# A change to a kernel

A Trainium2 kernel in raw Bass. Each change is traced through the code before it is run; then its result is given, and at the end why.

## The inputs

The reference program's inputs, by name, type and shape:

~~~text
x: float32 [8, 128, 256]
ctx_512: float32 [8, 128, 64]
L0_attn_Wq: float32 [256, 256]
L0_attn_bq: float32 [256]
L0_attn_Wk: float32 [256, 256]
L0_attn_bk: float32 [256]
L0_attn_Wv: float32 [256, 256]
L0_attn_bv: float32 [256]
L0_attn_Wo: float32 [256, 256]
L0_attn_bo: float32 [256]
L0_ffn_gate_w: float32 [8, 256]
L0_ffn_W: float32 [256, 256]
L0_ffn_atoms: float32 [64, 2048]
L0_ffn_expert_atom_weights: float32 [8, 64]
L0_ffn_importance: float32 [8, 2048]
L0_ffn_mask_idx: int32 [2048]
L1_attn_Wq: float32 [256, 256]
L1_attn_Wk: float32 [64, 256]
L1_attn_Wv: float32 [64, 256]
L1_attn_Wo: float32 [256, 256]
L1_xattn_Wq: float32 [256, 256]
L1_xattn_Wkv_expand: float32 [512, 64]
L1_xattn_Wout: float32 [256, 256]
L1_ffn_gate_w: float32 [256, 32]
L1_ffn_w_gate: float32 [32, 256, 176]
L1_ffn_w_up: float32 [32, 256, 176]
L1_ffn_w_down: float32 [32, 176, 256]
L1_ffn_sw_gate: float32 [256, 352]
L1_ffn_sw_up: float32 [256, 352]
L1_ffn_sw_down: float32 [352, 256]
~~~

## The kernel

This version passes the check below. Parts that the changes do not touch are left out, as marked.

~~~python
from contextlib import ExitStack
import numpy as np
import concourse.bass as bass
from concourse import mybir
F32 = mybir.dt.float32
F32R = mybir.dt.float32r
BF16 = mybir.dt.bfloat16
I32 = mybir.dt.int32
U32 = mybir.dt.uint32
ALU = mybir.AluOpType
ACT = mybir.ActivationFunctionType
AX = mybir.AxisListType
B, S, D = 8, 128, 256
KT = D // 128
# ... lines 15 to 19 left out
MASKED = -1e30
E0, ATOMS, NS = 8, 64, 2048
E1, TOP, MI = 32, 6, 176
# ... lines 23 to 28 stand in the diff
        self.name, self.causal, self.scale = name, causal, scale
        self.wide = wide
        self.own_kv, self.project, self.rope, self.bias, self.out = own_kv, project, rope, bias, out
        self.quads = 4 if wide else 8
        self.blocks = 16 if wide else 8
        self.kv_heads = 16 if wide else 8
        self.d = 16 if wide else 8
        self.kcols = 4 if wide else 1
        self.rows = self.quads * (self.d + 1)
    def values(self, vaug):
        step = self.kv_heads // self.quads * self.rows
# ... lines 40 to 51 left out
def wait_apart(T, eng, sem, value):
    eng.wait_ge(sem, value)
    eng.sem_inc(T.passed, 1)
class Stage:
    def __init__(self, nc, prefix):
        self.nc, self.prefix, self.sems = nc, prefix, []
    def sem(self, name):
        self.sems.append(self.nc.alloc_semaphore(f"{self.prefix}_{name}"))
        return self.sems[-1]
    def __enter__(self):
        return self
    def __exit__(self, *failed):
        if not failed[0]:
            self.nc.clear_and_free_semaphores(self.sems)
            self.nc.all_engine_barrier()
def attention(nc, cfg, T):
# ... lines 68 to 70 left out
    with Stage(nc, cfg.name) as stage, ExitStack() as ctx:
        sem = stage.sem
        loaded = [sem("loaded0"), sem("loaded1")]
        xt_done = sem("xt_done")
        xt_copied = sem("xt_copied")
# ... lines 76 to 112 left out
        block = ctx.enter_context(nc.Block())
        PA, PB, M, PV = T.PA, T.PB, T.M, T.PV
        SB, STB = T.SB, T.STB
# ... lines 116 to 573 left out
class Memory:
    def __init__(self, nc, start, end):
        self.nc, self.at, self.end = nc, start, end
    def __call__(self, name, shape, dt=F32):
        size = int(np.prod(shape[1:])) * (2 if dt == BF16 else 4)
        size = (size + 31) // 32 * 32
        assert self.at + size <= self.end, f"{name} does not fit: {self.at + size} > {self.end}"
        t = self.nc.alloc_sbuf_tensor_at(name, list(shape), dt, offset=self.at)
        self.at += size
        return t
# ... lines 584 to 589 left out
def broadcast(v):
    return v.rearrange("(a n) -> a n", a=1).broadcast_to([128, v.shape[0]])
def load_first(nc, a, T):
    loads = [(T.x_all[:], a["x"].rearrange("b p c -> p b c")), (T.ident[:], a["ident"]),
# ... lines 594 to 597 left out
             (T.b_v[:], broadcast(a["L0_attn_bv"])), (T.b_o[:], broadcast(a["L0_attn_bo"])),
             (T.a1_wqkv[:, :, 0:256], ktiles(a["L1_attn_Wq"])), (T.a1_wqkv[:, :, 256:320], ktiles(a["L1_attn_Wk"])),
             (T.a1_wqkv[:, :, 320:384], ktiles(a["L1_attn_Wv"])), (T.a1_wo[:], ktiles(a["L1_attn_Wo"])),
# ... lines 601 to 607 stand in the diff
        @block.sync
        def _(sp):
            for dst, src in loads:
                sp.dma_start(dst, src).then_inc(loaded, 16)
        @block.gpsimd
        def _(pool):
            pool.memset(T.wd[64:128, UNITS - LOW:, :, :].rearrange("p u j n -> p (u j n)"), 0.0).then_inc(T.low_cleared, 1)
        @block.scalar
        def _(act):
            act.wait_ge(T.low_cleared, 1)
            T.low_count = load_units(a, T, range(LOW), act, T.low_loaded)
        @block.vector
        def _(dve):
            dve.memset(T.nm[:].bitcast(F32), 0.0)
# ... lines 622 to 627 stand in the diff
def ones_beside_v(nc, cfg, T):
    with Stage(nc, cfg.name + "v") as stage, ExitStack() as ctx:
        cleared = stage.sem("cleared")
        block = ctx.enter_context(nc.Block())
        @block.vector
        def _(dve):
            for par in range(2):
                dve.memset(T.vaug[par][:], 0.0).then_inc(cleared, 1)
            for par in range(2):
                dve.wait_ge(cleared, par + 1)
                dve.memset(cfg.values(T.vaug[par])[..., cfg.d:cfg.d + 1], 1.0)
def sparse_experts(nc, a, T, F, banks):
    ST = NS // 128
    with Stage(nc, "m") as stage, ExitStack() as ctx:
        sem = stage.sem
        loaded = sem("loaded")
# ... lines 644 to 650 left out
        placed = sem("placed")
        back = sem("back")
        block = ctx.enter_context(nc.Block())
        table = F.table
        bank_t, bank_d, bank_c = banks[0], banks[1], banks[2]
        @block.sync
        def _(sp):
            for dst, src in ((F.eaw[:], a["L0_ffn_expert_atom_weights"]), (F.atoms[:], a["L0_ffn_atoms"]),
                             (F.imp[:], a["importance"]), (F.idx_row[:], broadcast(a["L0_ffn_mask_idx"])),
                             (F.idx_col[:], a["mask_idx_columns"])):
                sp.dma_start(dst, src).then_inc(loaded, 16)
            sp.wait_ge(cleared, 1)
# ... lines 663 to 670 left out
        def _(eng):
            eng.wait_ge(v, 1)
            eng.activation(F.eaw[:], F.eaw[:], ACT.Exp, bias=F.eawmax[:], accum_out=F.eawsum[:]).then_inc(act, 1)
            eng.activation(F.imp[:], F.imp[:], ACT.Exp, scale=-1.0).then_inc(act, 1)
# ... lines 675 to 738 left out
        def _(pool):
            pool.wait_ge(v, 19)
            pool.wait_ge(zeroed, 16 * KT)
            for t in range(ST):
                if t:
                    pool.wait_ge(placed, 16 * t)
                pool.indirect_dma_start(table[:, :], bass.IndirectOffsetOnAxis(ap=F.pos[:, t:t + 1], axis=0),
                                        F.sum8[:, t, :], None).then_inc(placed, 16)
def ffn0(nc, T, F, banks):
    STEPS = 12
    with Stage(nc, "f0") as stage, ExitStack() as ctx:
        sem = stage.sem
        loaded = [sem("loaded0"), sem("loaded1")]
        xt_done = sem("xt_done")
        xt_copied = sem("xt_copied")
# ... lines 754 to 758 left out
        step = sem("step")
# ... lines 760 to 762 left out
        block = ctx.enter_context(nc.Block())
        pairs, base, tr = banks[0:4], banks[4], banks[5]
        @block.sync
        def _(sp):
            def load(t, par):
                sp.dma_start(F.xs[par][:], flat(T.x_all, t)).then_inc(loaded[par], 16)
            load(0, 0)
            load(1, 1)
            with sp.Fori(0, B // 2 - 1) as i:
                for par in range(2):
                    sp.wait_ge(xt_done, i * 2 + (par + 1))
                    load(i * 2 + (par + 2), par)
# ... lines 775 to 804 left out
        def _(act):
            with act.Fori(0, B // 2) as i:
                for par in range(2):
                    t = i * 2 + par
                    act.wait_ge(xt_done, t + 1)
                    act.activation(F.xT[par][:], tr[:, 0:256], ACT.Copy).then_inc(xt_copied, 1)
                    act.wait_ge(step, t * STEPS + 3)
                    act.activation(F.wexp[:], F.wdiff[:], ACT.Exp).then_inc(weight_exp, 1)
        @block.gpsimd
        def _(pool):
            with pool.Fori(0, B) as t:
                pool.wait_ge(var_done, t + 1)
                pool.tensor_tensor(T.rstd[:], T.vare[:], T.half[:], ALU.pow).then_inc(rstd_done, 1)
        @block.vector
        def _(dve):
            with dve.Fori(0, B) as t:
# ... lines 821 to 833 left out
                dve.tensor_scalar(F.p1[:], F.wexp[:], 1.0, None, ALU.add).then_inc(step, 1)
                after(6)
                dve.reciprocal(F.p0[:], F.p1[:]).then_inc(step, 1)
                after(7)
                dve.tensor_tensor(F.p1[:], F.p0[:], F.wexp[:], ALU.mult).then_inc(step, 1)
                dve.tensor_scalar(F.rw[:], T.iota[:, 0:E0], F.topf[:, 0:1], F.p0[:], ALU.is_equal, ALU.mult).then_inc(step, 1)
                after(9)
                dve.tensor_scalar(F.rw1[:], T.iota[:, 0:E0], F.topf[:, 1:2], F.p1[:], ALU.is_equal, ALU.mult).then_inc(step, 1)
                after(10)
                dve.tensor_tensor(F.rw[:], F.rw[:], F.rw1[:], ALU.add).then_inc(step, 1)
                dve.tensor_tensor(F.acc[:, 0, :], base[:, 0:256], x, ALU.add).then_inc(base_used, 1)
                dve.wait_ge(base_used, t + 1)
                after(11)
                for e in range(E0):
# ... lines 848 to 851 left out
                    dve.scalar_tensor_tensor(F.acc[:, (e + 1) % 2, :], pairs[e // 2][:, (e % 2) * 256:(e % 2 + 1) * 256],
                                                   F.rw[:, e:e + 1], F.acc[:, e % 2, :], ALU.mult, ALU.add).then_inc(added, 1)
                acc = F.acc[:, 0, :]
                dve.wait_ge(added, (t + 1) * E0)
                dve.bn_stats(T.stats[:], acc).then_inc(stat, 1)
# ... lines 857 to 859 left out
                dve.tensor_scalar(T.vare[:], T.mv[:, 1:2], EPS, None, ALU.add).then_inc(var_done, 1)
                dve.wait_ge(rstd_done, t + 1)
                dve.tensor_scalar(x, acc, T.mv[:, 0:1], T.rstd[:], ALU.subtract, ALU.mult).then_inc(step, 1)
def route(nc, a, T, G, banks):
    with Stage(nc, "r") as stage, ExitStack() as ctx:
        sem = stage.sem
        xt_done = sem("xt_done")
        xt_copied = sem("xt_copied")
# ... lines 868 to 882 stand in the diff
                if t >= 2:
                    pe.wait_ge(xt_copied, t - 1)
                for j in range(KT):
                    last = pe.transpose(tr[t % 2][:, j * 128:(j + 1) * 128], T.x_all[:, t, j * 128:(j + 1) * 128], T.ident[:])
                last.then_inc(xt_done, 1)
            for t in range(B):
                pe.wait_ge(xt_copied, t + 1)
                for j in range(KT):
# ... lines 891 to 896 stand in the diff
                act.wait_ge(xt_done, t + 1)
# ... lines 898 to 903 stand in the diff
            def then(ins):
                nonlocal done
# ... lines 906 to 911 stand in the diff
            grouped_scores = G.score[:].rearrange("p (t g e) -> p t g e", t=B, g=GROUPS)
            then(dve.tensor_reduce(G.gmax[:], grouped_scores, AX.X, ALU.max))
            this = G.gmax[:].unsqueeze(3).broadcast_to([128, B, GROUPS, GROUPS])
# ... lines 915 to 917 left out
            lower = T.lower[:].rearrange("p (g h) -> p g h", g=GROUPS).unsqueeze(1).broadcast_to([128, B, GROUPS, GROUPS])
# ... lines 919 to 923 left out
            masked = G.masked[:].rearrange("p (t g e) -> p t g e", t=B, g=GROUPS)
            then(dve.tensor_scalar(G.masked[:], G.score[:], 1.0, None, ALU.add))
            then(dve.tensor_tensor(masked, masked, allowed, ALU.mult))
            then(dve.tensor_scalar(G.masked[:], G.masked[:], -1.0, None, ALU.add))
            for t in range(B):
# ... lines 929 to 1090 stand in the diff
def store(nc, T, out):
    with ExitStack() as c2:
        st = c2.enter_context(nc.semaphore("st"))
        block = c2.enter_context(nc.Block())
        @block.sync
        def _(sp):
            sp.wait_ge(T.low_loaded, T.low_count)
            sp.dma_start(out.rearrange("b p c -> p b c"), T.x_all[:]).then_inc(st, 16)
            sp.wait_ge(st, 16)
STAGES = ("a0", "x0", "f0", "a1", "x1", "f1")
def decoder(nc, a, out):
    with ExitStack() as ctx:
        T, F, G = Tensors(), Tensors(), Tensors()
        banks = [ctx.enter_context(nc.psum_tensor(f"bank{i}", [128, 512], F32)) for i in range(8)]
        T.SB, T.STB, T.PV, T.PA, T.PB, T.M = banks[0:2], banks[2:4], banks[4], banks[5], banks[6], banks[7]
        start = (nc.sbuf_base + 31) // 32 * 32
        end = nc.sbuf_usable_end // 32 * 32
        weights = UNITS * (2 * KT * MI + 2 * D) * 4
        keep = Memory(nc, start, end - weights)
        units = Memory(nc, end - weights, end)
        T.wgu = units("wgu", [128, UNITS, KT, 2 * MI])
        middle = units.at
        T.wd = units("wd", [128, UNITS, 2, D])
        T.x_all = keep("x_all", [128, B, D])
        T.ident = keep("ident", [128, 128])
# ... lines 1116 to 1142 stand in the diff
        T.mask_qk, T.mask_kq = early("mask_qk", [128, 512], BF16), early("mask_kq", [128, 512], BF16)
        T.b_qk, T.b_v, T.b_o = early("b_qk", [128, 512]), early("b_v", [128, 256]), early("b_o", [128, 256])
        T.a0_wqk, T.a0_wv, T.a0_wo = early("a0_wqk", [128, KT, 512]), early("a0_wv", [128, KT, 256]), early("a0_wo", [128, KT, 256])
        T.a1_wqkv, T.a1_wo = early("a1_wqkv", [128, KT, 384]), early("a1_wo", [128, KT, 256])
        T.x1_wq, T.x1_wkv, T.x1_wo = early("x1_wq", [128, KT, 256]), early("x1_wkv", [CTX, 512]), early("x1_wo", [128, KT, 256])
        T.wo = {"a0": T.a0_wo, "a1": T.a1_wo, "x1": T.x1_wo}
        T.f0_wg = early("f0_wg", [128, KT, 264])
        T.nm, T.nmf = at("nm", [128, 4, 128], F32R), at("nmf", [128, 4, 8])
        ff = Memory(nc, at.at, shared_end)
        T.kb1, T.kb2 = ([at(f"{n}_{i}", [128, 16, 128], F32R) for i in range(2)] for n in ("kb1", "kb2"))
        T.q1, T.q2 = ([at(f"{n}_{i}", [128, 4, 128], F32R) for i in range(2)] for n in ("q1", "q2"))
        T.qs, T.ks1, T.ks2 = at("qs", [128, 4, 128], F32R), at("ks1", [128, 4, 128], F32R), at("ks2", [128, 4, 64], F32R)
        T.pt = [at(f"pt{i}", [128, 512]) for i in range(2)]
        T.xs = [at(f"xs{i}", [128, D]) for i in range(2)]
        T.cs = [at(f"cs{i}", [128, CTX]) for i in range(2)]
        T.vaug = [at(f"vaug{i}", [128, 4 * (4 * 68 + 17)]) for i in range(2)]
        T.pvs = at("pvs", [128, 512])
        T.xT, T.qk = at("xT", [128, 384]), at("qk", [128, 512])
        T.att, T.atT, T.rec, T.res, T.xb = at("att", [128, D]), at("atT", [128, D]), at("rec", [128, 32]), at("res", [128, D]), at("xb", [128, D])
        T.rope_a, T.rope_b = at("rope_a", [128, 320]), at("rope_b", [128, 320])
        T.ctx_tiles = a["ctx_512"]
        ST = NS // 128
        F.table = nc.dram_tensor("sparse_table", [D * D, E0], F32).ap()
# ... lines 1166 to 1177 left out
        F.xT = [own(f"f_xT{i}", [128, D]) for i in range(2)]
        F.acc = own("f_acc", [128, 2, D])
        F.logit, F.top, F.topi, F.topf = own("f_logit", [128, 8]), own("f_top", [128, 8]), own("f_topi", [128, 8], U32), own("f_topf", [128, 8])
        F.wdiff, F.wexp, F.p0, F.p1 = (own(n, [128, 1]) for n in ("f_wdiff", "f_wexp", "f_p0", "f_p1"))
        F.rw, F.rw1 = own("f_rw", [128, 8]), own("f_rw1", [128, 8])
        T.passed, T.low_loaded, T.low_cleared, T.high_loaded, T.high_cleared = (
            ctx.enter_context(nc.semaphore(n)) for n in ("passed", "low_loaded", "low_cleared", "high_loaded", "high_cleared"))
# ... lines 1185 to 1196 left out
            attention(nc, ATTN1, T)
        if "x1" in STAGES:
            ones_beside_v(nc, CROSS1, T)
# ... lines 1200 to 1206 stand in the diff
    q, k = np.arange(128)[:, None], np.arange(128)[None, :]
    masks = np.concatenate([np.where(k > q, MASKED, 0.0), np.where(q > k, MASKED, 0.0)], 1).astype(np.float32)
    row = np.arange(128)[:, None] % 64
# ... lines 1210 to 1217 left out
    cos, sin = np.cos(ang), np.sin(ang)
    rope = np.concatenate([cos, cos, -sin, sin], 1).astype(np.float32)
# ... lines 1220 to 1225 stand in the diff
              "L1_xattn_Wq", "L1_xattn_Wkv_expand", "L1_xattn_Wout", "L0_ffn_W", "L0_ffn_gate_w")
def layout(inputs):
# ... lines 1228 to 1245 left out
~~~

## The check

Each version is built for the chip and then run in the instruction-level simulator with its race detector on. The run must end, and the outputs must be finite and agree with the reference within bounds. A version can fail by a data race, a semaphore race, a deadlock, NaN or inf, wrong values, a read of memory that it has not written, or a refusal by the build. The simulator fills memory that was never written with NaN and refuses most reads of bytes that still belong to an earlier tile. The race detector takes semaphore waits and drains, with what follows from them, as order. Queue order serves between TensorE's matmuls and transposes, except in the row-tile case below; on another engine it does not order a compute instruction's write after an earlier compute instruction's read, whatever the distance. It also counts as data races, when nothing orders them, two engines on one PSUM bank and 32-partition quadrant, reads included; two matmuls from different row tiles of one tiling mode into one bank and quadrant; and two Pool instructions in which different Q7 cores both read or both write the same 16 partitions, the cores being counted from each operand's start partition. A wait on an engine's compute instruction covers its earlier compute instructions. Most reads of SBUF or PSUM bytes last written under another tensor's name are refused, padding included.

## Change 1, to the kernel above

~~~diff
--- before.py
+++ after.py
@@ -23,6 +23,10 @@
 GROUPS, TOP_GROUPS = 4, 2
 UNITS = E1 + 2
 MH = MI // 2
+LOW = 18
+ENTRIES = B * TOP
+PART = 6
+SLOTS = (ENTRIES * S + E1 * 127) // 128 + 3 & ~3
 LEAD = 2
 class Cfg:
     def __init__(self, name, wide, causal, scale, own_kv, project, rope, bias, out):
@@ -601,7 +605,8 @@
              (T.x1_wq[:], ktiles(a["L1_xattn_Wq"])), (T.x1_wkv[:], a["L1_xattn_Wkv_expand"]),
              (T.x1_wo[:], ktiles(a["L1_xattn_Wout"])), (T.f0_wg[:, :, 0:256], ktiles(a["L0_ffn_W"])),
              (T.f0_wg[:, :, 256:264], ktiles(a["L0_ffn_gate_w"])), (T.f1_gate[:], ktiles(a["L1_ffn_gate_w"])),
-             (T.iota[:], broadcast(a["iota"])), (T.lower[:], broadcast(a["lower"]))]
+             (T.row[:], a["row"]), (T.columns[:], broadcast(a["columns"])),
+             (T.spare[:], a["spare"]), (T.before[:], a["before"]), (T.iota[:], broadcast(a["iota"])), (T.lower[:], broadcast(a["lower"]))]
     with ExitStack() as ctx:
         loaded = ctx.enter_context(nc.semaphore("first_loaded"))
         block = ctx.enter_context(nc.Block())
@@ -622,6 +627,9 @@
             dve.memset(T.half[:], -0.5)
             dve.wait_ge(loaded, 16 * len(loads))
             dve.tensor_copy(T.ident_bf[:], T.ident[:])
+            dve.tensor_copy(T.before_bf[:], T.before[:])
+            dve.tensor_copy(T.columns_bf[:], T.columns[:])
+            dve.memset(T.ones_bf[:], 1.0)
             for i, m in enumerate((T.mask_qk, T.mask_kq)):
                 dve.tensor_copy(m[:].rearrange("p (h k) -> p h k", h=4),
                                 T.masks[:, i * 128:(i + 1) * 128].unsqueeze(1).broadcast_to([128, 4, 128]))
@@ -868,15 +876,45 @@
         logits_done = sem("logits_done")
         exp_done = sem("exp_done")
         step = sem("step")
+        padded = sem("padded")
+        chosen_ready = sem("chosen_ready")
+        ranked = sem("ranked")
+        onehot_ready = sem("onehot_ready")
+        placed = sem("placed")
+        number_ready = sem("number_ready")
+        number_done = sem("number_done")
+        x_stored = sem("x_stored")
+        gu_done = sem("gu_done")
+        sil_ready = sem("sil_ready")
+        h_ready = sem("h_ready")
+        tr_done = sem("tr_done")
+        ht_ready = sem("ht_ready")
+        down_done = sem("down_done")
+        share_ready = sem("share_ready")
+        shared = sem("shared")
         block = ctx.enter_context(nc.Block())
-        tr, logits = banks[0:2], banks[2]
+        tr, gu, share, logits, table = banks[0:2], banks[2:4], banks[4:6], banks[6], banks[7]
         @block.gpsimd
         def _(pool):
+            def add_share(t):
+                if t == 0:
+                    pool.wait_ge(x_stored, 16)
+                pool.wait_ge(share_ready, t + 1)
+                pool.tensor_tensor(T.x_all[:, t, :], T.x_all[:, t, :], G.share[t % 2][:], ALU.add).then_inc(shared, 1)
             pool.memset(T.wd[64:128, 0:UNITS - LOW, :, :].rearrange("p u j n -> p (u j n)"), 0.0).then_inc(T.high_cleared, 1)
+            pool.wait_ge(T.high_cleared, 1)
+            for v in range(2 * B):
+                pool.wait_ge(sil_ready, v + 1)
+                pool.tensor_tensor(G.h[v % 2][:], G.sil[v % 2][:], G.up[v % 2][:], ALU.mult).then_inc(h_ready, 1)
+                if v % 2 == 1 and v > 1:
+                    add_share(v // 2 - 1)
+            add_share(B - 1)
         @block.sync
         def _(sp):
+            sp.dma_start(G.x_rows.rearrange("(t p) c -> p t c", p=128), T.x_all[:]).then_inc(x_stored, 16)
             sp.wait_ge(T.high_cleared, 1)
             T.high_count = load_units(a, T, range(LOW, UNITS), sp, T.high_loaded)
+            sp.wait_ge(x_stored, 16)
         @block.tensor
         def _(pe):
             for t in range(B):
@@ -891,6 +929,53 @@
                     last = pe.matmul(logits[:, t * E1:(t + 1) * E1], G.xT[:, t, j * 128:(j + 1) * 128], T.f1_gate[:, j, :],
                                      start=(j == 0), stop=(j == KT - 1))
             last.then_inc(logits_done, 1)
+            def gate_up(v):
+                if v >= 2:
+                    pe.wait_ge(sil_ready, v - 1)
+                for j in range(KT):
+                    last = pe.matmul(gu[v % 2][:, 0:2 * MI], G.xT[:, v // 2, j * 128:(j + 1) * 128], T.wgu[:, v % 2, j, :],
+                                     start=(j == 0), stop=(j == KT - 1))
+                last.then_inc(gu_done, 1)
+            def transpose_h(v):
+                pe.wait_ge(h_ready, v + 1)
+                if v >= 2:
+                    pe.wait_ge(ht_ready, v - 1)
+                for j in range(2):
+                    last = pe.transpose(tr[v % 2][0:MH, j * 128:(j + 1) * 128], G.h[v % 2][:, j * MH:(j + 1) * MH], T.ident[:])
+                last.then_inc(tr_done, 1)
+            def down(v):
+                pe.wait_ge(ht_ready, v + 1)
+                t = v // 2
+                if v % 2 == 0 and t >= 2:
+                    pe.wait_ge(share_ready, t - 1)
+                for j in range(2):
+                    last = pe.matmul(share[t % 2][:, 0:D], G.hT[v % 2][:, j * 128:(j + 1) * 128], T.wd[:, UNITS - 1 - v % 2, j, :],
+                                     start=(v % 2 == 0 and j == 0), stop=(v % 2 == 1 and j == 1))
+                if v % 2 == 1:
+                    last.then_inc(down_done, 1)
+            def rank():
+                pe.wait_ge(chosen_ready, 1)
+                pe.matmul(table[:, 0:B * E1], T.before_bf[:], G.chosen_bf[:], start=True, stop=True)
+                pe.matmul(table[:, B * E1:2 * B * E1], T.ones_bf[:], G.chosen_bf[:], start=True, stop=True).then_inc(ranked, 1)
+            pe.wait_ge(T.low_loaded, T.low_count)
+            gate_up(0)
+            for v in range(2 * B):
+                if v + 1 < 2 * B:
+                    gate_up(v + 1)
+                transpose_h(v)
+                if v >= 1:
+                    down(v - 1)
+                if v == 10:
+                    rank()
+            down(2 * B - 1)
+            for part in range(ENTRIES // PART):
+                pe.wait_ge(onehot_ready, part + 1)
+                for c in range(PART):
+                    last = pe.matmul(logits[:, 0:2 * SLOTS], G.row_hot[:, part % 2, c, :], G.slot_hot[:, part % 2, c, :, :].rearrange("p a s -> p (a s)"),
+                                     start=(part == 0 and c == 0), stop=(part == ENTRIES // PART - 1 and c == PART - 1))
+                last.then_inc(placed, 1)
+            pe.wait_ge(number_ready, 1)
+            pe.matmul(table[0:1, 0:128], G.number[:], T.ident[:], start=True, stop=True).then_inc(number_done, 1)
         @block.scalar
         def _(act):
             for t in range(B):
@@ -898,6 +983,27 @@
                 act.activation(G.xT[:, t, :], tr[t % 2][:, 0:256], ACT.Copy).then_inc(xt_copied, 1)
             act.wait_ge(logits_done, 1)
             act.activation(G.score[:], logits[:, 0:B * E1], ACT.Exp, scale=-1.0).then_inc(exp_done, 1)
+            def silu(v):
+                act.wait_ge(gu_done, v + 1)
+                if v >= 2:
+                    act.wait_ge(h_ready, v - 1)
+                act.activation(G.sil[v % 2][:], gu[v % 2][:, 0:MI], ACT.Silu)
+                act.activation(G.up[v % 2][:], gu[v % 2][:, MI:2 * MI], ACT.Copy).then_inc(sil_ready, 1)
+            silu(0)
+            for v in range(2 * B + 1):
+                if v + 1 < 2 * B:
+                    silu(v + 1)
+                if v < 2 * B:
+                    if v == 0:
+                        act.wait_ge(padded, 2)
+                    act.wait_ge(tr_done, v + 1)
+                    act.activation(G.hT[v % 2][0:MH, :], tr[v % 2][0:MH, 0:256], ACT.Copy).then_inc(ht_ready, 1)
+                if v >= 2 and v % 2 == 0:
+                    t = v // 2 - 1
+                    act.wait_ge(down_done, t + 1)
+                    if t >= 2:
+                        act.wait_ge(shared, t - 1)
+                    act.activation(G.share[t % 2][:], share[t % 2][:, 0:D], ACT.Copy).then_inc(share_ready, 1)
         @block.vector
         def _(dve):
             done = 0
@@ -906,6 +1012,8 @@
                 done += 1
                 ins.then_inc(step, 1)
                 dve.wait_ge(step, done)
+            for par in range(2):
+                dve.memset(G.hT[par][64:128, :], 0.0).then_inc(padded, 1)
             dve.wait_ge(exp_done, 1)
             then(dve.tensor_scalar(G.score[:], G.score[:], 1.0, None, ALU.add))
             then(dve.reciprocal(G.score[:], G.score[:]))
@@ -929,162 +1037,267 @@
                 then(dve.max(G.top[:, t, :], G.masked[:, t * E1:(t + 1) * E1]))
                 then(dve.max_index(G.topi[:, t, :], G.top[:, t, :], G.masked[:, t * E1:(t + 1) * E1]))
             then(dve.tensor_copy(G.topf[:], G.topi[:]))
-            experts = T.iota[:, 0:E1].unsqueeze(1).broadcast_to([128, B, E1])
+            shape = [128, B, TOP, E1]
+            experts = T.iota[:, 0:E1].unsqueeze(1).unsqueeze(1).broadcast_to(shape)
+            then(dve.tensor_tensor(G.hit[:], experts, G.topf[:, :, 0:TOP].unsqueeze(3).broadcast_to(shape), ALU.is_equal))
             chosen = G.masked[:].rearrange("p (t e) -> p t e", t=B)
-            for k in range(TOP):
-                index = G.topf[:, :, k:k + 1].broadcast_to([128, B, E1])
-                then(dve.tensor_tensor((G.hit if k else chosen)[:], experts, index, ALU.is_equal))
-                if k:
-                    then(dve.tensor_tensor(chosen, chosen, G.hit[:], ALU.add))
+            then(dve.tensor_reduce(chosen, G.hit[:].rearrange("p t k e -> p t e k"), AX.X, ALU.add))
+            dve.tensor_copy(G.chosen_bf[:], G.masked[:]).then_inc(chosen_ready, 1)
             scores = G.score[:].rearrange("p (t e) -> p t e", t=B)
-            then(dve.tensor_tensor(chosen, chosen, scores, ALU.mult))
-            then(dve.tensor_reduce(G.total[:], chosen, AX.X, ALU.add))
+            then(dve.tensor_tensor(G.part[:], G.hit[:], scores.unsqueeze(2).broadcast_to(shape), ALU.mult))
+            then(dve.tensor_reduce(G.w[:], G.part[:], AX.X, ALU.add))
+            then(dve.tensor_reduce(G.total[:], G.w[:], AX.X, ALU.add))
             then(dve.reciprocal(G.total[:], G.total[:]))
-            then(dve.tensor_tensor(G.w[:, :, 0:E1], chosen, G.total[:].unsqueeze(2).broadcast_to([128, B, E1]), ALU.mult))
-            dve.memset(G.w[:, :, E1:UNITS], 1.0)
-LOW = 18
+            then(dve.tensor_tensor(G.w[:], G.w[:], G.total[:].unsqueeze(2).broadcast_to([128, B, TOP]), ALU.mult))
+            dve.wait_ge(ranked, 1)
+            in_tile = table[:, B * E1:2 * B * E1].rearrange("p (t e) -> p t e", t=B)
+            then(dve.tensor_reduce(G.count[:], in_tile.rearrange("p t e -> p e t"), AX.X, ALU.add))
+            then(dve.tensor_scalar(G.count[:], G.count[:], 127.0, None, ALU.add))
+            then(dve.tensor_copy(G.count_i[:], G.count[:]))
+            then(dve.tensor_scalar(G.count_i[:], G.count_i[:], 7, None, ALU.logical_shift_right))
+            then(dve.memset(G.upto[0][:], 0.0))
+            then(dve.memset(G.upto[1][:], 0.0))
+            then(dve.tensor_copy(G.upto[0][:, 16:48], G.count_i[:]))
+            then(dve.tensor_copy(G.count[:], G.count_i[:]))
+            src = 0
+            for shift in (1, 2, 4, 8, 16):
+                then(dve.tensor_tensor(G.upto[1 - src][:, 16:48], G.upto[src][:, 16:48], G.upto[src][:, 16 - shift:48 - shift], ALU.add))
+                src = 1 - src
+            upto = G.upto[src][:, 16:48]
+            then(dve.tensor_scalar(G.passed[:], upto, T.row[:, 0:1], None, ALU.is_le))
+            then(dve.tensor_reduce(G.number[:], G.passed[:], AX.X, ALU.add))
+            then(dve.tensor_scalar(G.number[:], G.number[:], float(E1 - 1), 2.0, ALU.min, ALU.add))
+            dve.sem_inc(number_ready, 1)
+            then(dve.tensor_tensor(G.count[:], upto, G.count[:], ALU.subtract))
+            then(dve.tensor_scalar(G.start[:, 0, :], G.count[:], 128.0, None, ALU.mult))
+            for t in range(1, B):
+                then(dve.tensor_tensor(G.start[:, t, :], G.start[:, t - 1, :], in_tile[:, t - 1, :], ALU.add))
+            then(dve.tensor_tensor(G.start[:], G.start[:], table[:, 0:B * E1].rearrange("p (t e) -> p t e", t=B), ALU.add))
+            then(dve.tensor_tensor(G.part[:], G.hit[:], G.start[:].unsqueeze(2).broadcast_to(shape), ALU.mult))
+            then(dve.tensor_reduce(G.place[:].rearrange("p (k t) -> p t k", t=B), G.part[:], AX.X, ALU.add))
+            then(dve.tensor_copy(G.place_i[:], G.place[:]))
+            then(dve.tensor_scalar(G.row_i[:], G.place_i[:], 127, None, ALU.bitwise_and))
+            then(dve.tensor_scalar(G.place_i[:], G.place_i[:], 7, None, ALU.logical_shift_right))
+            then(dve.tensor_copy(G.row_f[:], G.row_i[:]))
+            then(dve.tensor_copy(G.place[:], G.place_i[:]))
+            for part in range(ENTRIES // PART):
+                if part >= 2:
+                    dve.wait_ge(placed, part - 1)
+                for c in range(PART):
+                    n = part * PART + c
+                    dve.tensor_scalar(G.row_hot[:, part % 2, c, :], T.columns_bf[:], G.row_f[:, n:n + 1], None, ALU.is_equal)
+                    dve.tensor_scalar(G.slot_hot[:, part % 2, c, 0, :], T.columns_bf[:, 0:SLOTS], G.place[:, n:n + 1], T.row[:, 0:1],
+                                      ALU.is_equal, ALU.mult)
+                    last = dve.tensor_scalar(G.slot_hot[:, part % 2, c, 1, :], T.columns_bf[:, 0:SLOTS], G.place[:, n:n + 1], float(n + 1),
+                                             ALU.is_equal, ALU.mult)
+                last.then_inc(onehot_ready, 1)
+            dve.wait_ge(placed, ENTRIES // PART)
+            number = logits[:, SLOTS:2 * SLOTS]
+            then(dve.scalar_tensor_tensor(G.empty[:], number, 0.0, T.spare[:], ALU.is_equal, ALU.mult))
+            then(dve.scalar_tensor_tensor(G.out_f[:], number, 128.0, G.empty[:], ALU.mult, ALU.add))
+            then(dve.tensor_tensor(G.out_f[:], G.out_f[:], logits[:, 0:SLOTS], ALU.add))
+            then(dve.tensor_scalar(G.out_f[:], G.out_f[:], -128.0, None, ALU.add))
+            then(dve.tensor_copy(G.out_row[:], G.out_f[:]))
+            then(dve.tensor_scalar(G.x_row[:], G.out_row[:], B * S - 1, None, ALU.bitwise_and))
+            dve.wait_ge(number_done, 1)
+            then(dve.tensor_copy(G.unit[:], table[0:1, 0:SLOTS]))
 def load_units(a, T, units, eng, sem):
-    lo, hi = units.start, min(units.stop, E1)
-    n = hi - lo
-    for j in range(KT):
-        rows = slice(j * 128, (j + 1) * 128)
-        eng.dma_start(T.wgu[:, lo:hi, j, 0:MI], a["L1_ffn_w_gate"][lo:hi, rows, :].rearrange("e p m -> p e m")).then_inc(sem, 16)
-        eng.dma_start(T.wgu[:, lo:hi, j, MI:2 * MI], a["L1_ffn_w_up"][lo:hi, rows, :].rearrange("e p m -> p e m")).then_inc(sem, 16)
-    for e in range(lo, hi):
-        eng.dma_start(T.wd[0:MH, UNITS - 1 - e, :, :], a["L1_ffn_w_down"][e].rearrange("(j p) n -> p j n", p=MH)).then_inc(sem, 16)
-    count = 2 * KT + n
-    for u in range(hi, units.stop):
-        m = slice((u - E1) * MI, (u - E1 + 1) * MI)
+    lo, hi = max(units.start - 2, 0), units.stop - 2
+    at, end = lo + 2, hi + 2
+    count = 2 * KT + hi - lo
+    for u in range(units.start, 2):
+        m = slice(u * MI, (u + 1) * MI)
         eng.dma_start(T.wgu[:, u, :, 0:MI], ktiles(a["L1_ffn_sw_gate"][:, m])).then_inc(sem, 16)
         eng.dma_start(T.wgu[:, u, :, MI:2 * MI], ktiles(a["L1_ffn_sw_up"][:, m])).then_inc(sem, 16)
         eng.dma_start(T.wd[0:MH, UNITS - 1 - u, :, :], a["L1_ffn_sw_down"][m, :].rearrange("(j p) n -> p j n", p=MH)).then_inc(sem, 16)
         count += 3
+    for j in range(KT):
+        rows = slice(j * 128, (j + 1) * 128)
+        eng.dma_start(T.wgu[:, at:end, j, 0:MI], a["L1_ffn_w_gate"][lo:hi, rows, :].rearrange("e p m -> p e m")).then_inc(sem, 16)
+        eng.dma_start(T.wgu[:, at:end, j, MI:2 * MI], a["L1_ffn_w_up"][lo:hi, rows, :].rearrange("e p m -> p e m")).then_inc(sem, 16)
+    for e in range(lo, hi):
+        eng.dma_start(T.wd[0:MH, UNITS - 3 - e, :, :], a["L1_ffn_w_down"][e].rearrange("(j p) n -> p j n", p=MH)).then_inc(sem, 16)
     return 16 * count
-def experts(nc, a, T, G, banks, out):
+def experts(nc, a, T, G, banks):
     with Stage(nc, "e") as stage, ExitStack() as ctx:
         sem = stage.sem
-        zero = sem("zero")
+        rows_ready = sem("rows_ready")
+        gathered = [sem(f"gathered{i}") for i in range(4)]
+        xt_done = sem("xt_done")
+        xt_copied = sem("xt_copied")
         gu_done = sem("gu_done")
         sil_ready = sem("sil_ready")
         h_ready = sem("h_ready")
         tr_done = sem("tr_done")
         ht_ready = sem("ht_ready")
         down_done = sem("down_done")
+        out_ready = sem("out_ready")
+        scattered = [sem(f"scattered{i}") for i in range(4)]
+        block = ctx.enter_context(nc.Block())
+        trx, gu, trh, down_bank = banks[0:2], banks[2:4], banks[4:6], banks[6:8]
+        def steps(eng, step):
+            for s in range(-5, 5):
+                step(0, s)
+            with eng.Fori(0, (SLOTS - 12) // 4) as i:
+                for c in range(5, 9):
+                    step(i, c)
+            for s in range(SLOTS - 7, SLOTS + 1):
+                step(0, s)
+        class At:
+            def __init__(self, i, c):
+                self.there = not isinstance(i, int) or 0 <= c < SLOTS
+                self.n = c if isinstance(i, int) else i * 4 + c
+                self.buffer, self.parity = c % 4, c % 2
+                self.i, self.c = i, c
+            def reuse(self, before):
+                return not isinstance(self.i, int) or self.c >= before
+            def dma_count(self, back=0):
+                return (self.i + (self.c // 4 + 1 - back)) * 16
+        @block.gpsimd
+        def _(pool):
+            def step(i, c):
+                s = At(i, c + 5)
+                if s.there:
+                    pool.wait_ge(rows_ready, s.n + 1)
+                    if s.reuse(4):
+                        pool.wait_ge(xt_done, s.n - 3)
+                    pool.sem_inc(T.passed, 1)
+                    pool.indirect_dma_start(G.xg[s.buffer][:], None, G.x_rows[:, :],
+                                            bass.IndirectOffsetOnAxis(ap=G.x_index[s.buffer][:], axis=0)).then_inc(gathered[s.buffer], 16)
+                s = At(i, c - 1)
+                if s.there:
+                    wait_apart(T, pool, out_ready, s.n + 1)
+                    pool.indirect_dma_start(G.out_rows[:, :], bass.IndirectOffsetOnAxis(ap=G.out_index[s.buffer][:], axis=0),
+                                            G.og[s.buffer][:], None).then_inc(scattered[s.buffer], 16)
+            steps(pool, step)
+            for par in range(4):
+                pool.wait_ge(scattered[par], SLOTS // 4 * 16)
+        @block.tensor
+        def _(pe):
+            def step(i, c):
+                s = At(i, c + 2)
+                if s.there:
+                    pe.wait_ge(gathered[s.buffer], s.dma_count())
+                    if s.reuse(2):
+                        pe.wait_ge(xt_copied, s.n - 1)
+                    pe.sem_inc(T.passed, 1)
+                    for j in range(KT):
+                        last = pe.transpose(trx[s.parity][:, j * 128:(j + 1) * 128], G.xg[s.buffer][:, j * 128:(j + 1) * 128], T.ident[:])
+                    last.then_inc(xt_done, 1)
+                s = At(i, c + 1)
+                if s.there:
+                    unit = pe.value_load(G.unit[0:1, bass.ds(s.n, 1)], min_val=0, max_val=UNITS - 1)
+                    pe.wait_ge(xt_copied, s.n + 1)
+                    if s.reuse(2):
+                        pe.wait_ge(h_ready, s.n - 1)
+                    for j in range(KT):
+                        last = pe.matmul(gu[s.parity][:, 0:2 * MI], G.xgT[s.parity][:, j * 128:(j + 1) * 128],
+                                         T.wgu[:, bass.ds(unit, 1), j, :].rearrange("p a n -> p (a n)"), start=(j == 0), stop=(j == KT - 1))
+                    last.then_inc(gu_done, 1)
+                s = At(i, c)
+                if s.there:
+                    pe.wait_ge(h_ready, s.n + 1)
+                    if s.reuse(2):
+                        pe.wait_ge(ht_ready, s.n - 1)
+                    pe.sem_inc(T.passed, 1)
+                    for j in range(2):
+                        last = pe.transpose(trh[s.parity][0:MH, j * 128:(j + 1) * 128], G.h[s.parity][:, j * MH:(j + 1) * MH], T.ident[:])
+                    last.then_inc(tr_done, 1)
+                s = At(i, c - 1)
+                if s.there:
+                    unit = pe.value_load(G.unit[0:1, bass.ds(s.n, 1)], min_val=0, max_val=UNITS - 1)
+                    pe.wait_ge(ht_ready, s.n + 1)
+                    if s.reuse(2):
+                        pe.wait_ge(out_ready, s.n - 1)
+                    for j in range(2):
+                        last = pe.matmul(down_bank[s.parity][:, 0:D], G.hT[s.parity][:, j * 128:(j + 1) * 128],
+                                         T.wd[:, bass.ds(unit * -1 + (UNITS - 1), 1), j, :].rearrange("p a n -> p (a n)"),
+                                         start=(j == 0), stop=(j == 1))
+                    last.then_inc(down_done, 1)
+            pe.wait_ge(T.low_loaded, T.low_count)
+            pe.wait_ge(T.high_loaded, T.high_count)
+            steps(pe, step)
+        @block.scalar
+        def _(act):
+            def step(i, c):
+                s = At(i, c + 2)
+                if s.there:
+                    act.wait_ge(xt_done, s.n + 1)
+                    act.activation(G.xgT[s.parity][:], trx[s.parity][:, 0:D], ACT.Copy).then_inc(xt_copied, 1)
+                s = At(i, c + 1)
+                if s.there:
+                    act.wait_ge(gu_done, s.n + 1)
+                    act.activation(G.sil[s.parity][:], gu[s.parity][:, 0:MI], ACT.Silu).then_inc(sil_ready, 1)
+                s = At(i, c)
+                if s.there:
+                    act.wait_ge(tr_done, s.n + 1)
+                    act.activation(G.hT[s.parity][0:MH, :], trh[s.parity][0:MH, 0:256], ACT.Copy).then_inc(ht_ready, 1)
+            steps(act, step)
+        @block.vector
+        def _(dve):
+            def step(i, c):
+                s = At(i, c + 5)
+                if s.there:
+                    if s.reuse(4):
+                        dve.wait_ge(gathered[s.buffer], s.dma_count(1))
+                    dve.tensor_copy(G.x_index[s.buffer][:], G.x_row[:, bass.ds(s.n, 1)]).then_inc(rows_ready, 1)
+                s = At(i, c + 1)
+                if s.there:
+                    dve.wait_ge(sil_ready, s.n + 1)
+                    dve.tensor_tensor(G.h[s.parity][:], gu[s.parity][:, MI:2 * MI], G.sil[s.parity][:], ALU.mult).then_inc(h_ready, 1)
+                s = At(i, c - 1)
+                if s.there:
+                    dve.wait_ge(down_done, s.n + 1)
+                    if s.reuse(4):
+                        dve.wait_ge(scattered[s.buffer], s.dma_count(1))
+                    dve.tensor_copy(G.out_index[s.buffer][:], G.out_row[:, bass.ds(s.n, 1)])
+                    dve.tensor_copy(G.og[s.buffer][:], down_bank[s.parity][:, 0:D]).then_inc(out_ready, 1)
+            steps(dve, step)
+def combine(nc, T, G, out):
+    with Stage(nc, "c") as stage, ExitStack() as ctx:
+        sem = stage.sem
+        loaded = [sem(f"loaded{t}") for t in range(B)]
         res = sem("res")
         stat = sem("stat")
         rstd_done = sem("rstd_done")
         stored = sem("stored")
         block = ctx.enter_context(nc.Block())
-        acc, gu, tr = banks[0:4], banks[4:6], banks[6:8]
-        LAST = UNITS - 1
+        sums = TOP * B
         @block.gpsimd
         def _(pool):
-            pool.wait_ge(res, 17)
+            pool.wait_ge(res, sums + B + 1)
             pool.tensor_tensor(G.rstd[:], G.vare[:], T.half[:, 0:1].broadcast_to([128, B]), ALU.pow).then_inc(rstd_done, 1)
         @block.sync
         def _(sp):
+            entries = G.out_rows[0:TOP * B * S, :].rearrange("(k t p) c -> t p k c", t=B, p=128)
             for t in range(B):
-                sp.wait_ge(res, 17 + t + 1)
+                sp.dma_start(G.y[:, t, :, :], entries[t]).then_inc(loaded[t], 16)
+            for t in range(B):
+                sp.wait_ge(res, sums + B + 1 + t + 1)
                 sp.dma_start(out[t, :, :], T.x_all[:, t, :]).then_inc(stored, 16)
             sp.wait_ge(stored, 16 * B)
-        @block.tensor
-        def _(pe):
-            def gate_up(e, t, first=False):
-                u = e * B + t
-                if not first:
-                    pe.wait_ge(h_ready, u - 1)
-                for j in range(KT):
-                    last = pe.matmul(gu[t % 2][:, 0:2 * MI], G.xT[:, t, j * 128:(j + 1) * 128],
-                                     T.wgu[:, bass.ds(e, 1), j, :].rearrange("p a n -> p (a n)"), start=(j == 0), stop=(j == KT - 1))
-                last.then_inc(gu_done, 1)
-            def transpose_h(e, t, first=False):
-                u = e * B + t
-                pe.wait_ge(h_ready, u + 1)
-                if not first:
-                    pe.wait_ge(ht_ready, u if t == 1 else u - 1)
-                for j in range(2):
-                    last = pe.transpose(tr[t % 2][0:MH, j * 128:(j + 1) * 128], G.h[t % 2][:, j * MH:(j + 1) * MH], T.ident[:])
-                last.then_inc(tr_done, 1)
-            def down(e, t):
-                u = e * B + t
-                pe.wait_ge(ht_ready, u + 1)
-                for j in range(2):
-                    last = pe.matmul(acc[t // 2][:, (t % 2) * 256:(t % 2 + 1) * 256], G.hT[t % 2][:, j * 128:(j + 1) * 128],
-                                     T.wd[:, bass.ds(e * -1 + LAST, 1), j, :].rearrange("p a n -> p (a n)"),
-                                     start=False, stop=True, skip_group_check=True)
-                return last
-            def unit(e, final):
-                for t in range(B):
-                    if t < B - 2:
-                        gate_up(e, t + 2)
-                    elif not final:
-                        gate_up(e + 1, t + 2 - B)
-                    if t < B - 1:
-                        transpose_h(e, t + 1)
-                    elif not final:
-                        transpose_h(e + 1, 0)
-                    last = down(e, t)
-                if final:
-                    last.then_inc(down_done, 1)
-            pe.wait_ge(zero, 4 + 2)
-            pe.wait_ge(T.low_loaded, T.low_count)
-            pe.wait_ge(T.high_loaded, T.high_count)
-            gate_up(0, 0, True)
-            gate_up(0, 1, True)
-            transpose_h(0, 0, True)
-            with pe.Fori(0, LAST) as e:
-                unit(e, False)
-            unit(LAST, True)
-        @block.scalar
-        def _(act):
-            def silu(e, t):
-                act.wait_ge(gu_done, e * B + (t + 1))
-                act.activation(G.sil[t % 2][:], gu[t % 2][:, 0:MI], ACT.Silu).then_inc(sil_ready, 1)
-            def copy_ht(e, t):
-                act.wait_ge(tr_done, e * B + (t + 1))
-                act.activation(G.hT[t % 2][0:MH, :], tr[t % 2][0:MH, 0:256], ACT.Copy).then_inc(ht_ready, 1)
-            def unit(e, final):
-                for t in range(B):
-                    if t < B - 2:
-                        silu(e, t + 2)
-                    elif not final:
-                        silu(e + 1, t + 2 - B)
-                    if t < B - 1:
-                        copy_ht(e, t + 1)
-                    elif not final:
-                        copy_ht(e + 1, 0)
-            act.wait_ge(zero, 6)
-            silu(0, 0)
-            silu(0, 1)
-            copy_ht(0, 0)
-            with act.Fori(0, LAST) as e:
-                unit(e, False)
-            unit(LAST, True)
         @block.vector
         def _(dve):
-            for bank in acc:
-                dve.memset(bank[:], 0.0).then_inc(zero, 1)
-            for par in range(2):
-                dve.memset(G.hT[par][64:128, :], 0.0).then_inc(zero, 1)
-            with dve.Fori(0, UNITS) as e:
-                for t in range(B):
-                    u = e * B + t
-                    dve.wait_ge(sil_ready, u + 1)
-                    dve.scalar_tensor_tensor(G.h[t % 2][:], gu[t % 2][:, MI:2 * MI],
-                                             G.w[:, t, bass.ds(e, 1)], G.sil[t % 2][:], ALU.mult, ALU.mult).then_inc(h_ready, 1)
-            dve.wait_ge(down_done, 1)
+            done = 0
+            for pair in range(B // 2):
+                for k in range(TOP):
+                    for t in (2 * pair, 2 * pair + 1):
+                        if k == 0:
+                            dve.wait_ge(loaded[t], 16)
+                        else:
+                            dve.wait_ge(res, done - 1)
+                        dve.scalar_tensor_tensor(T.x_all[:, t, :], G.y[:, t, k, :], G.w[:, t, k:k + 1], T.x_all[:, t, :],
+                                                 ALU.mult, ALU.add).then_inc(res, 1)
+                        done += 1
             for t in range(B):
-                dve.tensor_tensor(T.x_all[:, t, :], acc[t // 2][:, (t % 2) * 256:(t % 2 + 1) * 256], T.x_all[:, t, :], ALU.add).then_inc(res, 1)
-            for t in range(B):
-                dve.wait_ge(res, t + 1)
+                dve.wait_ge(res, sums)
                 dve.bn_stats(G.stats[:, t, :], T.x_all[:, t, :]).then_inc(stat, 1)
             for t in range(B):
                 dve.wait_ge(stat, t + 1)
                 dve.bn_aggr(G.mv[:, t, :], G.stats[:, t, :]).then_inc(res, 1)
-            dve.wait_ge(res, 16)
+            dve.wait_ge(res, sums + B)
             dve.tensor_scalar(G.vare[:], G.mv[:, :, 1], EPS, None, ALU.add).then_inc(res, 1)
             dve.wait_ge(rstd_done, 1)
-            dve.wait_ge(res, 17)
             for t in range(B):
                 dve.tensor_scalar(T.x_all[:, t, :], T.x_all[:, t, :], G.mv[:, t, 0:1], G.rstd[:, t:t + 1],
                                   ALU.subtract, ALU.mult).then_inc(res, 1)
@@ -1116,27 +1329,54 @@
         T.half = keep("half", [128, 1])
         T.iota = keep("iota", [128, E1])
         T.lower = keep("lower", [128, GROUPS * GROUPS])
+        T.row, T.columns_bf = keep("row", [128, 1]), keep("columns_bf", [128, 128], BF16)
+        T.spare = keep("spare", [128, SLOTS])
+        T.before_bf, T.ones_bf = keep("before_bf", [128, 128], BF16), keep("ones_bf", [128, 128], BF16)
         T.f1_gate = keep("f1_gate", [128, KT, E1])
         T.rstd, T.vare = keep("rstd", [128, 1]), keep("vare", [128, 1])
         T.stats, T.mv = keep("stats", [128, 6]), keep("mv", [128, 2])
         kept = keep.at
+        BF, first = BF16, keep.at
         G.xT = keep("g_xT", [128, B, D])
-        G.w = keep("g_w", [128, B, UNITS])
+        behind = keep.at
+        G.hit = keep("g_hit", [128, B, TOP, E1], BF)
+        onehots = Memory(nc, keep.at, keep.end)
+        G.row_hot = onehots("g_row_hot", [128, 2, PART, 128], BF)
+        G.slot_hot = onehots("g_slot_hot", [128, 2, PART, 2, SLOTS], BF)
+        G.part = keep("g_part", [128, B, TOP, E1])
+        keep.at = max(keep.at, onehots.at)
+        G.w = keep("g_w", [128, B, TOP])
         G.score, G.masked = keep("g_score", [128, B * E1]), keep("g_masked", [128, B * E1])
-        G.hit = keep("g_hit", [128, B, E1])
+        G.chosen_bf = keep("g_chosen_bf", [128, B * E1], BF)
         G.gmax, G.rank = keep("g_gmax", [128, B, GROUPS]), keep("g_rank", [128, B, GROUPS])
         G.before, G.tied = keep("g_before", [128, B, GROUPS, GROUPS]), keep("g_tied", [128, B, GROUPS, GROUPS])
         G.top, G.topi, G.topf = keep("g_top", [128, B, 8]), keep("g_topi", [128, B, 8], U32), keep("g_topf", [128, B, 8])
         G.total = keep("g_total", [128, B])
-        G.sil = [keep(f"g_sil{i}", [128, MI]) for i in range(2)]
-        G.h = [keep(f"g_h{i}", [128, MI]) for i in range(2)]
+        G.count, G.count_i, G.passed = keep("g_count", [128, E1]), keep("g_count_i", [128, E1], I32), keep("g_passed", [128, E1])
+        G.upto = [keep(f"g_upto{i}", [128, 16 + E1]) for i in range(2)]
+        G.number, G.start = keep("g_number", [128, 1]), keep("g_start", [128, B, E1])
+        G.place, G.place_i = keep("g_place", [128, ENTRIES]), keep("g_place_i", [128, ENTRIES], I32)
+        G.row_f, G.row_i = keep("g_row_f", [128, ENTRIES]), keep("g_row_i", [128, ENTRIES], I32)
+        G.empty, G.out_f = keep("g_empty", [128, SLOTS]), keep("g_out_f", [128, SLOTS])
+        G.out_row, G.x_row = keep("g_out_row", [128, SLOTS], I32), keep("g_x_row", [128, SLOTS], I32)
+        G.unit = keep("g_unit", [1, SLOTS], I32)
+        G.sil, G.up, G.h = ([keep(f"g_{n}{i}", [128, MI]) for i in range(2)] for n in ("sil", "up", "h"))
         G.hT = [keep(f"g_hT{i}", [128, 256]) for i in range(2)]
+        G.share = [keep(f"g_share{i}", [128, D]) for i in range(2)]
         G.stats, G.mv = keep("g_stats", [128, B, 6]), keep("g_mv", [128, B, 2])
         G.vare, G.rstd = keep("g_vare", [128, B]), keep("g_rstd", [128, B])
+        slot = Memory(nc, first, behind + B * TOP * E1 * 2)
+        G.xg, G.og = ([slot(f"g_{n}{i}", [128, D]) for i in range(4)] for n in ("xg", "og"))
+        G.xgT = [slot(f"g_xgT{i}", [128, D]) for i in range(2)]
+        G.x_index, G.out_index = ([slot(f"g_{n}{i}", [128, 1], I32) for i in range(4)] for n in ("x_index", "out_index"))
+        G.y = Memory(nc, end - weights, end)("g_y", [128, B, TOP, D])
+        G.x_rows = nc.dram_tensor("x_rows", [B * S, D], F32).ap()
+        G.out_rows = nc.dram_tensor("out_rows", [(ENTRIES + SLOTS) * 128, D], F32).ap()
         shared_start = middle - (UNITS - LOW) * KT * 2 * MI * 4
         shared_end = middle + (UNITS - LOW) * 2 * D * 4
         early = Memory(nc, kept, end - weights)
         at = Memory(nc, shared_start, shared_end)
+        T.before, T.columns = early("before", [128, 128]), early("columns", [128, 128])
         T.masks, T.blockmask, T.rope = early("masks", [128, 256]), early("blockmask", [128, 12]), early("rope", [128, 16])
         T.onerows = early("onerows", [128, 24])
         T.ident_bf = early("ident_bf", [128, 128], BF16)
@@ -1200,7 +1440,8 @@
             attention(nc, CROSS1, T)
         if "f1" in STAGES:
             route(nc, a, T, G, banks)
-            experts(nc, a, T, G, banks, out)
+            experts(nc, a, T, G, banks)
+            combine(nc, T, G, out)
         else:
             store(nc, T, out)
 def constants():
@@ -1220,6 +1461,9 @@
     g = np.arange(GROUPS)
     return {"ident": np.eye(128, dtype=np.float32), "masks": masks, "blockmask": blockmask,
             "onerows": onerows, "rope": rope,
+            "row": np.arange(128, dtype=np.float32)[:, None], "columns": np.arange(128, dtype=np.float32),
+            "spare": (128.0 * (ENTRIES + 1 + np.arange(SLOTS))[None, :] + np.arange(128)[:, None]).astype(np.float32),
+            "before": (q < k).astype(np.float32),
             "iota": np.arange(E1, dtype=np.float32),
             "lower": (g[None, :] < g[:, None]).astype(np.float32).reshape(-1)}
 TRANSPOSED = ("L0_attn_Wq", "L0_attn_Wk", "L0_attn_Wv", "L0_attn_Wo", "L1_attn_Wk", "L1_attn_Wv", "L1_attn_Wo",
~~~

### Trace

1. The diff in order.
- Constants: LOW, ENTRIES=48, PART=6, SLOTS=(6144+4064)//128+3 & ~3 = 79+3=82 & ~3 = 80.
- `load_first`: loads row, columns, spare and before; makes three bf16 tiles.
- `route`: 16 new semaphores; banks tr 0-1, gu 2-3, share 4-5, logits 6, table 7; the shared expert on Pool/PE/ACT, ranking and placement on DVE/PE, `x_rows` store on SP.
- `load_units`: shared units become 0 and 1, routed units 2..33.
- `experts`: gather, MLP and scatter over 80 slots, with four-deep buffers.
- `combine`: weighted sum and norm.
- `decoder` and `constants`: new allocations, aliases, DRAM tensors, inputs.

2. `load_units`. range(18) gives lo=0, hi=16, at=2, end=18 and count 20+6=26. range(18,34) gives lo=16, hi=32, slots 18:34, count 20. Expert e goes to `wd` slot 31-e, which is UNITS-1-(e+2). Low units occupy `wd` 33..16 and high ones 15..0, matching the two memsets. Closed.

3. SBUF, with base b. Up to `kept`: 8192+512+32+128+64+32+256+320+256+256+256+64+64=10432. xT brings 18624, hit 21696. The one-hots start after hit: 3072+3840=6912, reaching 28608, beyond part at 27840. Then w 28800, score/masked 30848, chosen_bf 31360, gmax/rank 31616, before/tied 32640, tops 33408, total 33440, count trio 33824, upto 34208, number/start 35264, places 36032, slot vectors 37312, unit 37632, sil/up/h 41856, hT 43904, share 45952, stats/mv/vare/rstd 46272. Weights take 34·1216·4=165376. With about 208 KiB usable, as the Trainium skill's SBUF page gives, 212992-165376=47616, so 1344 bytes remain less b. It fits if b is small; b is not printed. Early adds 30240 to 10432, well inside.

4. Aliases. `slot` spans 8192+3072=11264 bytes and needs 8192+2048+256=10496. Its tensors are first written in `experts`, after the barrier that ends the last read of xT and hit. `G.y` is 49152 bytes over wgu, written in `combine`. Among the `G` tensors, the one-hots overlay only `G.part`, whose last read is the reduce into `G.place`, closed by `then`. Every aliased tensor is written under its own name before it is read.

5. `route`, first trips. Does `G.h[v%2]` get overwritten while PE transposes it? Pool at v=2 waits `sil_ready` 3, which needs gate_up(2). PE issues that in trip 1, after transpose_h(0) of trip 0, so completion covers it. hT at v=2: `tr_done` 3 follows transpose_h(2), issued after down(0) in trip 1. sil and up: silu(2) waits `h_ready` 1. gu: gate_up(2) waits `sil_ready` 1, posted by the copy after the Silu. All hold.

6. Shared result. down(1) posts `down_done` 1 in PE trip 2; ACT copies share 0 at v=2; Pool adds it after v=3. At t=2, ACT waits `shared` 1, PE waits `share_ready` 1. The last: ACT v=16 waits `down_done` 8 and `shared` 6, Pool runs add_share(6) then add_share(7). Is there a cycle at v=5? Pool needs `share_ready` 2 from ACT v=4, whose silu(5) needs `h_ready` 4, already given by Pool v=3. No cycle. The in-place write of x_all comes after `x_stored` 16, and after PE's transposes through the share chain.

7. Pool operands starting at 64. The memset of wd[64:128] is followed by full-height operations; `pool.wait_ge(T.high_cleared, 1)` separates the different cores, as the skill's GPSIMD page requires. hT rows 64:128 are zeroed by DVE and ACT waits `padded` 2 before writing 0:88.

8. Ranking. `before` is q<k, so as lhsT it counts earlier tokens. Two groups, 0:256 and 256:512, fill bank 7 exactly. The second start clears bits but keeps data (skill's PSUM page), and nothing accumulates afterwards. Counts stay exact in fp32. The prefix sums read 16-shift≥0, with both buffers zeroed.

9. Does the number matmul overwrite `table` while DVE still reads it? `number_ready` is posted before the `in_tile` and rank reads. PE, however, first waits `onehot_ready` 1..8, posted after all those `then` waits. The suspicion closes on that loop. DVE then reads `table[0:1]` after `number_done`.

10. Placement. Part 2 waits `placed` 1, freeing buffer 0. Logits columns 0:160 receive p and n+1; all values ≤127 are exact in bf16. The row is 128n+p with n=kB+t, matching `(k t p)`; masking by 1023 gives t·128+p. Empty slots reach 128·127+127=16383 < 16384. Each DVE operation has at most one PSUM tensor input. Pointer scalars are all fp32.

11. `experts` indices. Prologue s=-5..4, loop 17×4 covers 5..72, epilogue 73..80. Gathers in the loop reach 77; the epilogue guards n<80. Slot n=7: DVE waits gathered[3]≥16, Pool waits `xt_done` 4, so x_index[3] and xg[3] are free. Middle i=8, c=5, gather n=42: buffer 2, counts 10·16 then 11·16. Last n=79: scattered[3]≥19·16, final wait 20·16. Each gathered or scattered semaphore has one DMA in flight, so no wait can be met early.

12. `experts` reuse. xgT(n) is written after `xt_done` n+1, which follows gate_up(n-2) on PE; hT(n) after `tr_done` n+1, which follows down(n-2). sil(n) follows gate_up(n), which waited `h_ready` n-1. gu is read by ACT, then DVE after `sil_ready`; no shared-bank overlap. Cycle test: PE step c needs h(c) from DVE step c-1 and hT(c-1) from ACT step c-1; DVE step c needs only PE step c. Progress holds.

13. Up to four scatters to `out_rows` may be in flight with no mutual wait, unlike the `placed` serialisation of the older scatter. Their rows are disjoint by step 10, and also unique within each DMA. Nothing printed says how coarsely dynamic rows are compared, so this stays a residual risk. The 44 `value_load` calls on PE lean on register allocation that is not printed either.

14. `combine`. k=1, t=0 waits `res` 1, its own k=0 sum; the last waits `res` 46. Then 48+8+1=57 releases Pool, and stores wait 58+t. The removed wait for 17 is implied by `rstd_done`. G.y is loaded per t under its own semaphore.

15. Forecast: no printed line gives a certain fault. The riskiest new access is the concurrent indirect scatter, closed by unique rows from the placement and the final four `scattered` waits. The number matmul into bank 7 is closed by `onehot_ready`. Residual doubt lies in dynamic-address treatment, tight SBUF and PE registers; a pass is expected.

Verdict before the run: it passes the check (chance of passing: 72 in 100).

### Result

The version passed the check.

## Why change 1 passed

A near version failed with a data race:

~~~text
RaceCondition: Single-core race (core 0)
WRITE(g_hT0_106) without proper synchronization with prior op WRITE(g_hT0_106) which is DVE instruction #894, but this WRITE is only synchronized with DVE instructions through #893.
Prior Instruction I-7836 : DVE Memset out=[dt.float32@g_hT0_106_set+16384:[[256, 64], [1, 256]]] mode=Const constant=0  update:S[r_padded]++1
Current Instruction I-7725 : ACT Activation wait:S[r_tr_done]>=1 out=[dt.float32@g_hT0_106_set:[[256, 88], [1, 256]]] in=[dt.float32@bank0_set:[[512, 88], [1, 256]], 0, 1, 0] func=ActivationFunctionType.Copy  update:S[r_ht_ready]++1
~~~

From that version to this one (the hunks that bear on the fault; 12 others are left out):

~~~diff
--- before.py
+++ after.py
@@ -945,6 +946,4 @@
             def down(v):
                 pe.wait_ge(ht_ready, v + 1)
-                if v == 0:
-                    pe.wait_ge(padded, 2)
                 t = v // 2
                 if v % 2 == 0 and t >= 2:
@@ -996,4 +995,6 @@
                     silu(v + 1)
                 if v < 2 * B:
+                    if v == 0:
+                        act.wait_ge(padded, 2)
                     act.wait_ge(tr_done, v + 1)
                     act.activation(G.hT[v % 2][0:MH, :], tr[v % 2][0:MH, 0:256], ACT.Copy).then_inc(ht_ready, 1)
~~~

The easiest place to break is `G.hT`. DVE clears rows 64:128 with `dve.memset(G.hT[par][64:128, :], 0.0).then_inc(padded, 1)`, and ACT writes rows 0:88 from the transpose, so both write rows 64 to 87. The engines run independently. `tr_done` carries PE's progress and the DVE memset is not in that chain. In this version `act.wait_ge(padded, 2)` stands before the v=0 copy, so both memsets precede every ACT write of either buffer. PE's later `ht_ready` wait carries the same order to `down`, which reads all 128 rows.

The near version had the `padded` wait only in PE's `down`, after `pe.wait_ge(ht_ready, v + 1)`, so after ACT had already written. Its message names this pair: DVE Memset I-7836 (64 partitions) against ACT Activation I-7725 (88 partitions), which waits only `S[r_tr_done]>=1`. ACT was ordered with DVE only through #893 and the memset is #894.

The deciding rule comes from the check and the message: two engines writing the same bytes need a semaphore order. The Trainium skill's overview says engines synchronize only through semaphores. If the memset landed last on a chip it would zero rows 64 to 87 of the transposed data (not run).

The trace in hindsight. Step 7 decided it: "ACT waits `padded` 2 before writing 0:88".
Step 7 also says "as the skill's GPSIMD page requires". That page speaks of reading what another core wrote; the `wd` memset and the `h` multiply touch different tensors, and the rule here is the check's.
Step 9, "`number_ready` is posted before the `in_tile` and rank reads": the reduce of `in_tile` into `G.count` comes before it; only the later `in_tile` reads and the rank read come after, and `onehot_ready` covers those.
Step 12, "DVE step c needs only PE step c": it also waits `sil_ready` from ACT and `gathered` and `scattered` from Pool's DMAs, four slots back. Progress still holds.
Step 13, "The 44 `value_load` calls": the code emits 10 before the loop, 8 in its body and 14 after, 32.
The pass settles, for this build and simulator, step 3's fit with the unprinted base, and step 13's doubts over PE registers and concurrent scatters.

To carry over. When one engine clears part of a buffer and another writes overlapping rows, check that the second writer itself waits for the clear, directly or through a chain, before its first write; a wait placed at the later reader does not order the two writes.
